# A change to a kernel

A Trainium2 kernel in raw Bass. Each change is traced through the code before it is run; then its result is given, and at the end why.

## The inputs

The reference program's inputs, by name, type and shape:

~~~text
x: float32 [4, 64, 256]
ctx_1024: float32 [4, 1024, 256]
L0_xattn_Wq: float32 [256, 1024]
L0_xattn_Wk: float32 [256, 1024]
L0_xattn_Wv: float32 [256, 1024]
L0_xattn_Wo: float32 [1024, 256]
L0_xattn_bo: float32 [256]
L0_attn_Wq: float32 [256, 256]
L0_attn_Wk: float32 [256, 256]
L0_attn_Wv: float32 [256, 256]
L0_attn_rel_bias_table: float32 [1023, 16]
L0_attn_ln_gamma: float32 [256]
L0_attn_ln_beta: float32 [256]
L0_ffn_Wq: float32 [16, 256, 16]
L0_ffn_Wk: float32 [16, 256, 16]
L0_ffn_Wv: float32 [16, 256, 16]
L0_ffn_gate_W: float32 [256, 8]
L0_ffn_W1: float32 [8, 256, 1024]
L0_ffn_b1: float32 [8, 1024]
L0_ffn_W2: float32 [8, 1024, 256]
L0_ffn_b2: float32 [8, 256]
L0_ffn_ln1_g: float32 [256]
L0_ffn_ln1_b: float32 [256]
L0_ffn_ln2_g: float32 [256]
L0_ffn_ln2_b: float32 [256]
~~~

## The kernel

This version passes the check below. Parts that the changes do not touch are left out, as marked.

~~~python
from contextlib import ExitStack
import concourse.bass as bass
from concourse import mybir
P = 128
ALU = mybir.AluOpType
ACT = mybir.ActivationFunctionType
F32 = mybir.dt.float32
F32R = mybir.dt.float32r
BF16 = mybir.dt.bfloat16
U32 = mybir.dt.uint32
AX_X = mybir.AxisListType.X
EPS = 1e-5
def perceiver_block(nc, a, out):
    NB, NQ, D = a["x"].shape
    NC_ = a["ctx"].shape[1]
    NT = NB * NQ // P
    KD = D // P
    NH = 16
    INNER = a["xattn_Wq"].shape[1]
    DH = INNER // NH
    NPAIR = NH // 2
    HD = D // NH
    HC = P // HD
    JT = NC_ // P
    ROWS = 512
    TG = ROWS // P
    GB = NH * NQ // ROWS
    NG = GB * NB
    NE, _, FF = a["W1"].shape
    FT = FF // P
    TOK = NB * NQ
    XSCALE = float(DH) ** -0.5
    SSCALE = float(D) ** -0.5
    HEADS_G = ROWS // NQ
    assert (NT, KD, NPAIR, JT, TG, GB, FT, TOK) == (2, 2, 8, 8, 4, 2, 8, 256)
    ctx = ExitStack()
    with ctx:
        def sem(name):
            return ctx.enter_context(nc.semaphore(name))
        def halves(name):
            return [sem(f"{name}_{t}") for t in range(NT)]
        def sb(stack, name, shape, dt=F32):
            return stack.enter_context(nc.sbuf_tensor(name, shape, dt))
        S = ctx.enter_context(nc.psum_tensor("S", [P, 4, 512], F32))
        T = ctx.enter_context(nc.psum_tensor("T", [P, 2, 512], F32))
        U = ctx.enter_context(nc.psum_tensor("U", [P, 2, 512], F32))
# ... lines 47 to 49 left out
        ident = sb(ctx, "ident", [P, P])
        ident_bf = sb(ctx, "ident_bf", [P, P], BF16)
        headmask = sb(ctx, "headmask", [P, HC])
        causal = sb(ctx, "causal", [P, NQ])
        causal_bf = sb(ctx, "causal_bf", [P, NQ], BF16)
# ... lines 55 to 67 left out
        b2 = sb(ctx, "b2", [NE, D])
# ... lines 69 to 72 left out
        cT = sb(ctx, "cT", [NE, TOK])
# ... lines 74 to 81 left out
        WkT = sb(ra, "WkT", [P, NPAIR, D])
# ... lines 83 to 85 left out
        ctxT_raw = sb(ra, "ctxT_raw", [P, KD, NC_])
        ctx_raw = sb(ra, "ctx_raw", [P, JT // 2, D])
        pT_hi = sb(ra, "pT_hi", [P, 4, ROWS], F32R)
        pT_lo = sb(ra, "pT_lo", [P, 4, ROWS], F32R)
        Wq = sb(ra, "Wq", [P, KD, INNER])
        Qblk = sb(ra, "Qblk", [P, NB, NPAIR, 2, NQ])
        UT = sb(ra, "UT", [P, KD, NH, TOK])
        Wv = Wq
        OT = Qblk[:, :, :, :, :].rearrange("p b h c q -> p (b h c q)")[:, 0:NPAIR * TOK].rearrange(
# ... lines 95 to 101 left out
        E = sb(rd, "E", [P, NT, NH, NQ])
        PT = sb(rd, "PT", [P, NT, NPAIR, P])
# ... lines 104 to 109 left out
        h32 = sb(rc, "h32", [P, 4, 2, TOK])
        Wraw = [None, None]
        Wraw[0] = sb(rc, "Wraw_0", [P, 2, KD * FF])
        y = sb(rc, "y", [P, NT, D])
        xin = sb(rc, "xin", [P, NT, D])
        fin = sb(rc, "fin", [P, NT, D])
        acc = sb(rc, "acc", [P, NT, D])
        yT = sb(rc, "yT", [P, KD, TOK])
        yT_hi = sb(rc, "yT_hi", [P, KD, TOK], F32R)
        yT_lo = sb(rc, "yT_lo", [P, KD, TOK], F32R)
        Wraw[1] = sb(rc, "Wraw_1", [P, 2, KD * FF])
        Whi = sb(rc, "Whi", [P, 2, 2, KD * FF], F32R)
        Wlo = sb(rc, "Wlo", [P, 2, 2, KD * FF], F32R)
        rc.close()
        in_x = sem("in_x")
        in_ident = sem("in_ident")
        in_const = sem("in_const")
        in_Wq = sem("in_Wq")
        in_WkT = sem("in_WkT")
        in_vec = sem("in_vec")
        in_ctxT = sem("in_ctxT")
        in_ctx = sem("in_ctx")
        in_Wv = sem("in_Wv")
        in_Wo = sem("in_Wo")
        in_later = sem("in_later")
        in_W1 = [sem(f"in_W1_{i}") for i in range(2)]
        in_W2 = [sem(f"in_W2_{i}") for i in range(2)]
        stored = sem("stored")
        qblk_zero = sem("qblk_zero")
        q_mm = sem("q_mm")
        q_a = sem("q_a")
        q_v = sem("q_v")
# ... lines 142 to 151 left out
        inv_ok = sem("inv_ok")
        norm_ok = sem("norm_ok")
        tr_ok = sem("tr_ok")
        pT_hi_ok = sem("pT_hi_ok")
# ... lines 156 to 168 left out
        rstd_ok = sem("rstd_ok")
# ... lines 170 to 194 left out
        cbf_ok = sem("cbf_ok")
# ... lines 196 to 203 left out
        cT_ok = sem("cT_ok")
        b2_mm = sem("b2_mm")
# ... lines 206 to 212 left out
        last_mm = sem("last_mm")
        acc_ok = sem("acc_ok")
        res_ok = sem("res_ok")
        fin_ok = sem("fin_ok")
        def f(t):
            return t.bitcast(F32)
        def bc(t, dim, n):
            t = t.unsqueeze(dim)
            return t.broadcast_to([*t.shape[:dim], n, *t.shape[dim + 1:]])
        ctx_v = a["ctx"].rearrange("b (j p) d -> b p j d", p=P)
        ctxT_v = a["ctxT"].rearrange("b (k p) n -> b p k n", p=P)
        W1_v = a["W1"].rearrange("e (k p) f -> e p k f", p=P)
        W2_v = a["W2"].rearrange("e (f p) d -> e p f d", p=P)
        x_v = a["x"].rearrange("b q d -> (b q) d").rearrange("(t p) d -> p t d", p=P)
        out_v = out.rearrange("b q d -> (b q) d").rearrange("(t p) d -> p t d", p=P)
        block = ctx.enter_context(nc.Block())
        @block.sync
        def _(sp):
            sp.dma_start(xr[:, :, :], x_v).then_inc(in_x, 16)
            sp.dma_start(ident[:, :], a["ident"]).then_inc(in_ident, 16)
            for dst, name in ((headmask, "headmask"), (causal, "causal"), (iota8, "iota8")):
                sp.dma_start(dst[:, :], a[name]).then_inc(in_const, 16)
            sp.dma_start(Wq[:, :, :], a["xattn_Wq"].rearrange("(k p) n -> p k n", p=P)).then_inc(in_Wq, 16)
            sp.dma_start(WkT[:, :, :], a["xattn_WkT"].rearrange("(r p) d -> p r d", p=P)).then_inc(in_WkT, 16)
            sp.dma_start(ctxT_raw[:, :, :], ctxT_v[0]).then_inc(in_ctxT, 16)
            sp.dma_start(ctx_raw[:, :, :], ctx_v[0][:, 0:JT // 2, :]).then_inc(in_ctx, 16)
            for i, name in enumerate(("bo", "gamma", "beta", "g1", "b1n", "g2", "b2n")):
                sp.dma_start(vec[:, i, :], a[name].partition_broadcast(P)).then_inc(in_vec, 16)
            sp.wait_ge(q_mm, 4)
            sp.dma_start(Wv[:, :, :], a["xattn_Wv"].rearrange("(k p) n -> p k n", p=P)).then_inc(in_Wv, 16)
            for s in range(2):
                for i, name in enumerate(("q", "k", "v")):
                    sp.dma_start(self_w[:, s, i, :, :],
                                 a[f"self{s}_{name}"].rearrange("(k p) n -> p k n", p=P)).then_inc(in_later, 16)
            sp.dma_start(gate[:, :, :], a["gate"].rearrange("(k p) n -> p k n", p=P)).then_inc(in_later, 16)
            sp.dma_start(b1T[:, :, :], a["b1"].rearrange("p (e f) -> p e f", e=NE)).then_inc(in_later, 16)
            sp.dma_start(b2[:, :], a["b2"]).then_inc(in_later, 16)
            sp.dma_start(biasT[:, :, :], a["biasT"]).then_inc(in_later, 16)
            sp.wait_ge(ctx_lo_ok, JT // 2)
            sp.dma_start(ctx_raw[:, :, :], ctx_v[0][:, JT // 2:JT, :]).then_inc(in_ctx, 16)
            with sp.Fori(0, NB - 1) as b:
                sp.wait_ge(ctxT_lo_ok, b * 4 + 4)
                sp.dma_start(ctxT_raw[:, :, :], ctxT_v[bass.ds(b + 1, 1)].rearrange("o p k n -> p (o k) n")
                             ).then_inc(in_ctxT, 16)
                for half in range(2):
                    sp.wait_ge(ctx_lo_ok, b * JT + JT + half * (JT // 2))
                    sp.dma_start(ctx_raw[:, :, :],
                                 ctx_v[bass.ds(b + 1, 1), :, half * (JT // 2):(half + 1) * (JT // 2), :].rearrange(
                                     "o p j d -> p (o j) d")).then_inc(in_ctx, 16)
            sp.wait_ge(ctxT_lo_ok, 4 * NB)
            sp.dma_start(Wo, a["xattn_Wo"].rearrange("(r p) d -> p r d", p=P)).then_inc(in_Wo, 16)
            def load_expert(i, e, m):
                src = (W1_v, W2_v)[m]
                src = src[e] if isinstance(e, int) else src[bass.ds(e, 1)].rearrange("o p k n -> p (o k) n")
                sp.dma_start(Wraw[i][:, m, :].rearrange("p (k n) -> p k n", k=(KD, FT)[m]), src
                             ).then_inc((in_W1, in_W2)[m][i], 16)
            sp.wait_ge(tr_ok, (NG - 1) * JT)
            for m in range(2):
                load_expert(0, 0, m)
            sp.wait_ge(wo_mm[0], 1)
            sp.wait_ge(wo_mm[1], 1)
            for m in range(2):
                load_expert(1, 1, m)
            with sp.Fori(0, NE // 2 - 1) as turn:
                e = turn * 2
                for i in range(2):
                    sp.wait_ge(w_lo_ok, (e + i) * 8 + 4)
                    load_expert(i, e + (i + 2), 0)
                    sp.wait_ge(w_lo_ok, (e + i) * 8 + 8)
                    load_expert(i, e + (i + 2), 1)
            for t in range(NT):
                sp.wait_ge(fin_ok, t + 1)
                sp.dma_start(out_v[:, t, :], fin[:, t, :]).then_inc(stored, 16)
            sp.wait_ge(stored, 16 * NT)
        @block.tensor
        def _(pe):
            mm = nc.tensor.matmul
            def passes3(dst, l_hi, l_lo, r_hi, r_lo, start, stop):
                mm(dst, l_hi, r_hi, start=start, stop=False)
                mm(dst, l_hi, r_lo, start=False, stop=False)
                return mm(dst, l_lo, r_hi, start=False, stop=stop)
            def transpose_rows(t, src, dst, ready):
                for k in range(KD):
                    last = nc.tensor.transpose(dst[:, k * P:(k + 1) * P], src[:, t, k * P:(k + 1) * P], ident[:, :])
                last.then_inc(ready, 1)
            def absorbed_query(g, b, par):
                for k in range(KD):
                    for r in range(TG):
                        pair = TG * g + r
                        last = mm(S[:, 2 * par + k, r * P:(r + 1) * P], WkT[:, pair, k * P:(k + 1) * P],
                                  Qblk[:, b, pair, :, :] if isinstance(b, int) else
                                  Qblk[:, bass.ds(b, 1), pair, :, :].rearrange("p o c q -> p (o c) q"),
                                  start=True, stop=True)
                last.then_inc(qp_mm, 1)
            def scores(gp, r, par, half):
                for k in range(KD):
                    last = passes3(S[:, 2 * par + half, :], qp_hi[:, gp, k, r * P:(r + 1) * P],
                                   qp_lo[:, gp, k, r * P:(r + 1) * P],
                                   ctxT_hi[:, k, half * 512:(half + 1) * 512],
                                   ctxT_lo[:, k, half * 512:(half + 1) * 512], k == 0, k == KD - 1)
                if half == 1:
                    last.then_inc(sim_ok, 1)
            def transpose_probs(gp, j):
                for r in range(TG):
                    last = nc.tensor.transpose(T[:, j % 2, r * P:(r + 1) * P], probs[:, gp, r, j * P:(j + 1) * P],
                                               ident[:, :])
                last.then_inc(tr_ok, 1)
            def attend(G, b, j):
                pe.wait_ge(pT_lo_ok, G * JT + (j + 1))
                pe.wait_ge(ctx_lo_ok, b * JT + (j + 1))
                if j == 0:
                    pe.wait_ge(ut_a, G + 1)
                    pe.wait_ge(ut_v, G + 1)
                for k in range(KD):
                    last = passes3(U[:, k, :], ctx_hi[:, j, k * P:(k + 1) * P], ctx_lo[:, j, k * P:(k + 1) * P],
                                   pT_hi[:, j % 4, :], pT_lo[:, j % 4, :], j == 0, j == JT - 1)
                last.then_inc(av_ok, 1)
            def first_slot(G, gp):
                pe.wait_ge(norm_ok, G * TG + TG)
                transpose_probs(gp, 0)
            def group(b, g):
                G = b * GB + g
                gp, nxt, nb = g, 1 - g, b + g
                par = (g + 1) % 2
                transpose_probs(gp, 1)
                absorbed_query(nxt, nb, par)
                attend(G, b, 0)
                transpose_probs(gp, 2)
                attend(G, b, 1)
                for r in range(TG):
                    if r == 0:
                        pe.wait_ge(qp_lo_ok, G + 2)
                        pe.wait_ge(ctxT_lo_ok, nb * 4 + 2)
                    if r >= 2:
                        pe.wait_ge(exp_ok, G * TG + (TG + r - 1))
                    scores(nxt, r, (par + 1 + r) % 2, 0)
                    if r == 0:
                        pe.wait_ge(ctxT_lo_ok, nb * 4 + 4)
                    scores(nxt, r, (par + 1 + r) % 2, 1)
                    transpose_probs(gp, r + 3)
                    attend(G, b, r + 2)
                transpose_probs(gp, 7)
                attend(G, b, 6)
                first_slot(G + 1, nxt)
                attend(G, b, 7)
            pe.wait_ge(in_ident, 16)
            for n in range(10):
                mm(U[:, 0, 0:P], ident[:, :], ident[:, :], start=True, stop=True)
            for t in range(NT):
                pe.wait_ge(xn_ok[t], 1)
                transpose_rows(t, xn, T[:, t, :], xnT_mm[t])
            pe.wait_ge(in_Wq, 16)
            for t in range(NT):
                pe.wait_ge(xnT_ok[t], 1)
            def queries(n):
                for i in range(2):
                    pair = 2 * n + i
                    for k in range(KD):
                        last = mm(query_bank[n][:, i * TOK:(i + 1) * TOK], Wq[:, k, pair * P:(pair + 1) * P],
                                  xnT[:, k, :], start=(k == 0), stop=(k == KD - 1))
                last.then_inc(q_mm, 1)
            queries(0)
            queries(1)
            pe.wait_ge(in_WkT, 16)
            pe.wait_ge(q_a, 2)
            pe.wait_ge(q_v, 2)
            absorbed_query(0, 0, 0)
            queries(2)
            pe.wait_ge(qp_lo_ok, 1)
            pe.wait_ge(ctxT_lo_ok, 2)
            for r in range(TG):
                if r >= 2:
                    pe.wait_ge(exp_ok, r - 1)
                scores(0, r, (1 + r) % 2, 0)
                if r == 0:
                    pe.wait_ge(ctxT_lo_ok, 4)
                scores(0, r, (1 + r) % 2, 1)
            queries(3)
            pe.wait_ge(q_a, 4)
            pe.wait_ge(q_v, 4)
            first_slot(0, 0)
            with pe.Fori(0, NB - 1) as b:
                group(b, 0)
                group(b, 1)
            group(NB - 1, 0)
            def heads_T(t):
                pe.wait_ge(in_Wv, 16)
                pe.wait_ge(ut_a, (t + 1) * NG // 2 + 1)
                pe.wait_ge(ut_v, (t + 1) * NG // 2 + 1)
                for h in range(NH):
                    pair, c = h // 2, h % 2
                    for k in range(KD):
                        last = mm(front[t][c * DH:(c + 1) * DH, pair // 4, (pair % 4) * P:(pair % 4 + 1) * P],
                                  Wv[:, k, h * DH:(h + 1) * DH], UT[:, k, h, t * P:(t + 1) * P],
                                  start=(k == 0), stop=(k == KD - 1))
                    if h % 8 == 7:
                        last.then_inc(o_mm[t], 1)
            def out_product(t):
                pe.wait_ge(in_Wo, 16)
                pe.wait_ge(o_a[t], 1)
                pe.wait_ge(o_v[t], 1)
                for pair in range(NPAIR):
                    last = mm(back[t][:, 0, 0:D], OT[:, pair, t * P:(t + 1) * P], Wo[:, pair, :],
                              start=(pair == 0), stop=(pair == NPAIR - 1))
                last.then_inc(wo_mm[t], 1)
            def rows_T(s, t):
                pe.wait_ge(xn_ok[t], s + 2)
                transpose_rows(t, xn if s == 0 else xin, back[t][:, 1, :], xnT_mm[t])
# ... lines 421 to 433 left out
            def values(s, t):
                for i in range(2):
                    b = 2 * t + i
                    for k in range(KD):
                        for c in range(2):
                            last = mm(front[t][c * NQ:(c + 1) * NQ, 1, i * D:(i + 1) * D],
                                      xnT[:, k, b * NQ:(b + 1) * NQ], self_w[:, s, 2, k, :],
                                      start=(k == 0), stop=(k == KD - 1), skip_group_check=True)
                last.then_inc(v_mm[t], 1)
            def self_scores(s, t):
                pe.wait_ge(sq_ok[t], s + 1)
                for c in range(KD):
                    pe.wait_ge((kb_v, kb_a)[c][t], s + 1)
                    if s == 1:
                        pe.wait_ge(cbf_ok, 1)
                        mm(back[t][:, c, :], ident_bf[:, :], bc(causal_bf[:, :], 1, HC), start=True, stop=False,
                           skip_group_check=True)
# ... lines 451 to 455 left out
            def transpose_exps(s, t):
                for c in range(KD):
                    if c == 1:
                        pe.wait_ge(vb_a[t], s + 1)
                        pe.wait_ge(vb_v[t], s + 1)
                    pe.wait_ge(sexp_ok[t], KD * s + c + 1)
                    for r in range(4):
                        pair = 4 * c + r
                        last = nc.tensor.transpose(front[t][:, c, r * P:(r + 1) * P],
                                                   E[:, t, 2 * pair:2 * pair + 2, :], ident[:, :])
                    last.then_inc(str_mm[t], 1)
            def times_v(t, n, c, weights):
                for i in range(2):
                    for pair in range(4 * c, 4 * c + 4):
                        w = slice(pair * 2 * (HD + 1), (pair + 1) * 2 * (HD + 1))
                        last = mm(back[t][i * NQ:(i + 1) * NQ, n, w], weights(i, pair),
                                  Vblk[:, 2 * t + i, pair, :, :], start=True, stop=True, skip_group_check=True)
                return last
            def bias_product(t):
                times_v(t, 1, 0, lambda i, pair: biasT[:, pair, :])
                times_v(t, 1, 1, lambda i, pair: biasT[:, pair, :]).then_inc(bv_mm[t], 1)
            def self_out(s, t):
                for c in range(KD):
                    pe.wait_ge((pt_a, pt_v)[c][t], s + 1)
                    last = times_v(t, 0, c, lambda i, pair: PT[:, t, pair, i * NQ:(i + 1) * NQ])
                last.then_inc(ao_mm[t], 1)
            def y_T(t):
                pe.wait_ge(y_ok[t], 1)
                transpose_rows(t, y, back[t][:, 1, :], yT_mm)
            G = NG - 1
            transpose_probs(1, 1)
            heads_T(0)
            attend(G, NB - 1, 0)
            transpose_probs(1, 2)
            attend(G, NB - 1, 1)
            transpose_probs(1, 3)
            attend(G, NB - 1, 2)
            out_product(0)
            transpose_probs(1, 4)
# ... lines 495 to 519 left out
            self_out(0, 1)
            values(1, 0)
            self_scores(1, 0)
            rows_T(1, 1)
            queries_keys(1, 1)
            values(1, 1)
            transpose_exps(1, 0)
            self_scores(1, 1)
            self_out(1, 0)
            transpose_exps(1, 1)
            self_out(1, 1)
            y_T(0)
            y_T(1)
            def hidden(e, i, f2):
                if f2 == 0:
                    pe.wait_ge(w_lo_ok, e * 8 + 4)
                if not isinstance(e, int) or e > 0:
                    pe.wait_ge(relu_ok, (e - 1) * 4 + (f2 + 1))
                for ft in (2 * f2, 2 * f2 + 1):
                    for k in range(KD):
                        w = slice(k * FF + ft * P, k * FF + (ft + 1) * P)
                        last = passes3(S[:, f2, (ft % 2) * TOK:(ft % 2 + 1) * TOK], Whi[:, i, 0, w], Wlo[:, i, 0, w],
                                       yT_hi[:, k, :], yT_lo[:, k, :], k == 0, k == KD - 1)
                last.then_inc(h_mm, 1)
            def expert_half(e, i, f2, t):
                pe.wait_ge(h_lo_ok, e * 4 + (f2 + 1))
                if f2 == 0:
                    pe.wait_ge(w_lo_ok, e * 8 + 8)
                    pe.wait_ge(acc_ok, e * NT + NT)
                for ft in (2 * f2, 2 * f2 + 1):
                    w = slice(ft * D, (ft + 1) * D)
                    l_hi = hT_hi[:, i, ft, t * P:(t + 1) * P]
                    l_lo = hT_lo[:, i, ft, t * P:(t + 1) * P]
                    last = passes3((T, U)[i][:, t, 0:D], l_hi, l_lo, Whi[:, i, 1, w], Wlo[:, i, 1, w],
                                   ft == 0, ft == FT - 1)
                return last
            def expert_out(e, i, f2):
                for t in range(NT):
                    last = expert_half(e, i, f2, t)
                last.then_inc(eo_mm, 1)
# ... lines 560 to 563 left out
            for t in range(NT):
                for k in range(KD):
                    last = mm(U[:, t, 0:NE], yT[:, k, t * P:(t + 1) * P], gate[:, k, :],
                              start=(k == 0), stop=(k == KD - 1))
                last.then_inc(lg_mm, 1)
            hidden(0, 0, 2)
            hidden(0, 0, 3)
            with pe.Fori(0, NE // 2 - 1) as turn:
                e = turn * 2
                for f2 in range(4):
# ... lines 574 to 577 left out
                    hidden(e + 2, 0, f2)
                    expert_out(e + 1, 1, f2)
            for f2 in range(4):
                hidden(NE - 1, 1, f2)
                expert_out(NE - 2, 0, f2)
            pe.wait_ge(cw_ok, NT)
            pe.wait_ge(relu_ok, NE * 4)
            for t in range(NT):
                last = nc.tensor.transpose(S[0:NE, 0, t * P:(t + 1) * P], cw[:, t, :], ident[:, :])
            last.then_inc(cT_mm, 1)
            for f2 in range(4):
                last = expert_half(NE - 1, 1, f2, 0)
            last.then_inc(last_mm, 1)
            pe.wait_ge(cT_ok, 1)
            for t in range(NT):
                last = mm(S[:, 1, t * D:(t + 1) * D], cT[:, t * P:(t + 1) * P], b2[:, :], start=True, stop=True)
            last.then_inc(b2_mm, 1)
            for f2 in range(4):
                last = expert_half(NE - 1, 1, f2, 1)
            last.then_inc(last_mm, 1)
        @block.scalar
        def _(act):
            def copy(dst, src, scale=1.0):
                return nc.scalar.activation(dst, src, ACT.Copy, scale=scale)
            def rows_T(stage, t, src):
                act.wait_ge(xnT_mm[t], stage + 1)
                copy(xnT[:, :, t * P:(t + 1) * P],
                     src[:, 0:D].rearrange("p (k q) -> p k q", k=KD)).then_inc(xnT_ok[t], 1)
            act.sem_inc(ut_a, 1)
# ... lines 607 to 609 left out
            def queries(n):
                act.wait_ge(q_mm, n + 1)
                copy(Qblk[0:DH, :, 2 * n:2 * n + 2, 0, :].rearrange("p b r q -> p r b q"),
                     query_bank[n][0:DH, :].rearrange("p (r b q) -> p r b q", r=2, b=NB)).then_inc(q_a, 1)
            for n in range(2):
                queries(n)
            def split_query(G, gp, par):
                act.wait_ge(qp_mm, G + 1)
                copy(qp_hi[:, gp, :, :], S[:, 2 * par:2 * par + 2, :], XSCALE).then_inc(qp_hi_ok, 1)
            def split_ctxT(b, pieces=range(4)):
                act.wait_ge(in_ctxT, b * 16 + 16)
                if not isinstance(b, int) or b > 0:
                    act.wait_ge(sim_ok, b * (GB * TG))
                for n in pieces:
                    k, c = n % 2, n // 2
                    copy(ctxT_hi[:, k, c * 512:(c + 1) * 512],
                         ctxT_raw[:, k, c * 512:(c + 1) * 512]).then_inc(ctxT_hi_ok, 1)
            def exponentials(G, gp, r, par):
                act.wait_ge(max_ok, G * TG + (r + 1))
                nc.scalar.activation(probs[:, gp, r, :], S[:, 2 * par:2 * par + 2, :].rearrange("p a n -> p (a n)"),
                                     ACT.Exp, bias=negmax[:, gp, r:r + 1],
                                     accum_out=rowsum[:, gp, r:r + 1]).then_inc(exp_ok, 1)
            def split_probs(G, j):
                act.wait_ge(tr_ok, G * JT + (j + 1))
                copy(pT_hi[:, j % 4, :], T[:, j % 2, :]).then_inc(pT_hi_ok, 1)
            def group(b, g):
                G = b * GB + g
                nxt = 1 - g
                par = (g + 1) % 2
                split_probs(G, 1)
                if g == 1:
                    split_ctxT(b + 1, range(2))
                split_query(G + 1, nxt, par)
                if g == 1:
                    split_ctxT(b + 1, range(2, 4))
                split_probs(G, 2)
                for r in range(TG):
                    split_probs(G, r + 3)
                    exponentials(G + 1, nxt, r, (par + 1 + r) % 2)
                split_probs(G, 7)
                split_probs(G + 1, 0)
                act.wait_ge(av_ok, G * JT + JT)
                copy(UT[:, 0, g * HEADS_G:(g + 1) * HEADS_G,
                        b * NQ:(b + 1) * NQ] if isinstance(b, int) else
                     UT[:, 0, g * HEADS_G:(g + 1) * HEADS_G, bass.ds(b * NQ, NQ)],
                     U[:, 0, :].rearrange("p (h q) -> p h q", h=HEADS_G)).then_inc(ut_a, 1)
# ... lines 656 to 667 left out
            def heads_T(t):
                act.wait_ge(o_mm[t], 1)
                copy(OT[:, 0:4, t * P:(t + 1) * P],
                     front[t][:, 0, :].rearrange("p (r t) -> p r t", r=4)).then_inc(o_a[t], 1)
# ... lines 672 to 684 left out
            def query_T(s, t):
                act.wait_ge(qk_mm[t], s + 1)
                copy(qT[:, :, t * P:(t + 1) * P],
                     front[t][:, 0, 0:TOK].rearrange("p (c t) -> p c t", c=KD)).then_inc(sq_ok[t], 1)
            def keys(s, t):
                for h in range(HC):
                    last = copy(kblk[:, 1, 2 * t:2 * t + 2, h, :],
                                front[t][:, 0, 2 * P:3 * P].rearrange("p (b q) -> p b q", b=2), headmask[:, h:h + 1])
                last.then_inc(kb_a[t], 1)
            def values(s, t):
                act.wait_ge(v_mm[t], s + 1)
                act.wait_ge(vzero, 3)
                copy(Vblk[0:NQ, 2 * t:2 * t + 2, :, 0, 0:HD],
                     front[t][0:NQ, 1, :].rearrange("p (b r c e) -> p b r c e", b=2, r=NPAIR, c=2)[:, :, :, 0, :]
                     ).then_inc(vb_a[t], 1)
            def self_exp(s, t):
                for c in range(KD):
                    w = slice(c * HC, (c + 1) * HC)
                    act.wait_ge(shift_ok[t], KD * s + c + 1)
                    nc.scalar.activation(E[:, t, w, :], E[:, t, w, :], ACT.Exp, scale=SSCALE).then_inc(sexp_ok[t], 1)
            def exps_T(s, t):
                act.wait_ge(str_mm[t], KD * s + 1)
                copy(PT[:, t, 0:4, :], front[t][:, 0, :].rearrange("p (r q) -> p r q", r=4)).then_inc(pt_a[t], 1)
            G = NG - 1
# ... lines 709 to 717 left out
            values(0, 0)
            act.wait_ge(av_ok, G * JT + JT)
            copy(UT[:, 0, HEADS_G:2 * HEADS_G, (NB - 1) * NQ:NB * NQ],
                 U[:, 0, :].rearrange("p (h q) -> p h q", h=HEADS_G)).then_inc(ut_a, 1)
# ... lines 722 to 746 left out
            def relu(e, i, f2):
                act.wait_ge(h_mm, e * 4 + (f2 + 1))
                if not isinstance(e, int) or e > 0:
                    act.wait_ge(h_lo_ok, (e - 1) * 4 + (f2 + 1))
                for c in range(2):
                    ft = 2 * f2 + c
                    bias = b1T[:, e, ft:ft + 1] if isinstance(e, int) else b1T[:, bass.ds(e, 1), ft]
                    last = nc.scalar.activation(h32[:, f2, c, :], S[:, f2, c * TOK:(c + 1) * TOK], ACT.Relu,
                                                bias=bias)
                last.then_inc(relu_ok, 1)
# ... lines 757 to 781 left out
            act.wait_ge(cT_mm, 1)
            copy(cT[:, :], S[0:NE, 0, 0:TOK]).then_inc(cT_ok, 1)
        @block.vector
        def _(dve):
            count = [0]
            def link(ins):
                count[0] += 1
                ins.then_inc(chain, 1)
                dve.wait_ge(chain, count[0])
            sub = ALU.subtract
            def statistics(t, src):
                link(nc.vector.bn_stats(stats[:, t, :], src))
                link(nc.vector.bn_aggr(mv[:, t, 0:2], stats[:, t, :]))
                nc.vector.tensor_scalar(mv[:, t, 2:3], mv[:, t, 1:2], EPS, None, ALU.add).then_inc(mv_ok, 1)
            def centred(n, t, src, dst):
                dve.wait_ge(rstd_ok, n + 1)
                return nc.vector.tensor_scalar(dst, src, mv[:, t, 0:1], rstd[:, t:t + 1], sub, ALU.mult)
            def scaled_residual(n, t, src, scale, dst):
                link(nc.vector.scalar_tensor_tensor(out=src, in0=src, scalar=mv[:, t, 0:1], in1=scale, op0=sub,
                                                    op1=ALU.mult))
                dve.wait_ge(rstd_ok, n + 1)
                return nc.vector.scalar_tensor_tensor(out=dst, in0=src, scalar=rstd[:, t:t + 1], in1=xb[:, t, :],
                                                      op0=ALU.mult, op1=ALU.add)
            dve.sem_inc(ut_v, 1)
            dve.wait_ge(in_x, 16)
            for t in range(NT):
                statistics(t, xr[:, t, :])
            for t in range(NT):
                centred(t, t, xr[:, t, :], xn[:, t, :]).then_inc(xn_ok[t], 1)
            dve.wait_ge(in_const, 48)
            nc.vector.tensor_copy(ident_bf[:, :], ident[:, :])
            nc.vector.tensor_copy(causal_bf[:, :], causal[:, :]).then_inc(cbf_ok, 1)
            def split_ctxT(b, pieces=range(4)):
                for n in pieces:
                    k, c = n % 2, n // 2
                    w = slice(c * 512, (c + 1) * 512)
                    dve.wait_ge(ctxT_hi_ok, b * 4 + (n + 1))
                    nc.vector.tensor_tensor(ctxT_lo[:, k, w], ctxT_raw[:, k, w], f(ctxT_hi[:, k, w]),
                                            sub).then_inc(ctxT_lo_ok, 1)
            dve.wait_ge(qblk_zero, 1)
            def queries(n):
                dve.wait_ge(q_mm, n + 1)
                nc.vector.tensor_copy(Qblk[DH:P, :, 2 * n:2 * n + 2, 1, :].rearrange("p b r q -> p r b q"),
                                      query_bank[n][DH:P, :].rearrange("p (r b q) -> p r b q", r=2, b=NB)
                                      ).then_inc(q_v, 1)
            def split_query(G, gp, par):
                dve.wait_ge(qp_hi_ok, G + 1)
                nc.vector.scalar_tensor_tensor(out=qp_lo[:, gp, :, :], in0=S[:, 2 * par:2 * par + 2, :],
                                               scalar=XSCALE, in1=f(qp_hi[:, gp, :, :]), op0=ALU.mult,
                                               op1=sub).then_inc(qp_lo_ok, 1)
            def row_max(G, gp, r, par):
                dve.wait_ge(sim_ok, G * TG + (r + 1))
                nc.vector.tensor_reduce(out=negmax[:, gp, r:r + 1],
                                        in_=S[:, 2 * par:2 * par + 2, :].rearrange("p a n -> p (a n)"),
                                        axis=AX_X, op=ALU.max, negate=True).then_inc(max_ok, 1)
            def row_scale(G, gp, r):
                dve.wait_ge(exp_ok, G * TG + (r + 1))
                nc.vector.reciprocal(rowinv[:, gp, r:r + 1], rowsum[:, gp, r:r + 1]).then_inc(inv_ok, 1)
                dve.wait_ge(inv_ok, G * TG + (r + 1))
                nc.vector.tensor_scalar(probs[:, gp, r, :], probs[:, gp, r, :], rowinv[:, gp, r:r + 1], None,
                                        ALU.mult).then_inc(norm_ok, 1)
            def split_probs(G, j):
                dve.wait_ge(pT_hi_ok, G * JT + (j + 1))
                nc.vector.tensor_tensor(pT_lo[:, j % 4, :], T[:, j % 2, :], f(pT_hi[:, j % 4, :]),
                                        sub).then_inc(pT_lo_ok, 1)
            def group(b, g):
                G = b * GB + g
                nxt = 1 - g
                par = (g + 1) % 2
                split_probs(G, 1)
                if g == 1:
                    split_ctxT(b + 1, range(2))
                split_query(G + 1, nxt, par)
                if g == 1:
                    split_ctxT(b + 1, range(2, 4))
                split_probs(G, 2)
                for r in range(TG):
                    row_max(G + 1, nxt, r, (par + 1 + r) % 2)
                    split_probs(G, r + 3)
                    row_scale(G + 1, nxt, r)
                split_probs(G, 7)
                split_probs(G + 1, 0)
                dve.wait_ge(av_ok, G * JT + JT)
                nc.vector.tensor_copy(UT[:, 1, g * HEADS_G:(g + 1) * HEADS_G,
                                         b * NQ:(b + 1) * NQ] if isinstance(b, int) else
                                      UT[:, 1, g * HEADS_G:(g + 1) * HEADS_G, bass.ds(b * NQ, NQ)],
                                      U[:, 1, :].rearrange("p (h q) -> p h q", h=HEADS_G)).then_inc(ut_v, 1)
            queries(0)
            queries(1)
            split_ctxT(0, range(2))
            split_query(0, 0, 0)
            split_ctxT(0, range(2, 4))
            queries(2)
            row_max(0, 0, 0, 1)
            for r in range(1, TG):
                row_max(0, 0, r, (1 + r) % 2)
                row_scale(0, 0, r - 1)
            row_scale(0, 0, TG - 1)
            queries(3)
            split_probs(0, 0)
            with dve.Fori(0, NB - 1) as b:
                group(b, 0)
                group(b, 1)
            group(NB - 1, 0)
            def heads_T(t):
                dve.wait_ge(o_mm[t], 2)
                nc.vector.tensor_copy(OT[:, 4:8, t * P:(t + 1) * P],
                                      front[t][:, 1, :].rearrange("p (r t) -> p r t", r=4)).then_inc(o_v[t], 1)
            def first_residual(t):
                dve.wait_ge(xb_ok, NT)
                dve.wait_ge(wo_mm[t], 1)
                link(nc.vector.tensor_tensor(xr[:, t, :], back[t][:, 0, 0:D], xb[:, t, :], ALU.add))
                statistics(t, xr[:, t, :])
            def keys(s, t):
                dve.wait_ge(qk_mm[t], s + 1)
                nc.vector.tensor_tensor(kblk[:, 0, 2 * t:2 * t + 2, :, :],
                                        bc(back[t][:, 0, 0:P].rearrange("p (b q) -> p b q", b=2), 2, HC),
                                        bc(bc(headmask[:, :], 1, 2), 3, NQ), ALU.mult).then_inc(kb_v[t], 1)
            def values(s, t):
                dve.wait_ge(v_mm[t], s + 1)
                dve.wait_ge(vzero, 3)
                nc.vector.tensor_copy(
                    Vblk[NQ:P, 2 * t:2 * t + 2, :, 1, 0:HD],
                    front[t][NQ:P, 1, :].rearrange("p (b r c e) -> p b r c e", b=2, r=NPAIR, c=2)[:, :, :, 1, :]
                ).then_inc(vb_v[t], 1)
            def shift(s, t):
                for c in range(KD):
                    w = slice(c * HC, (c + 1) * HC)
                    dve.wait_ge(sc_mm[t], KD * s + c + 1)
                    sc = back[t][:, c, :].rearrange("p (h j) -> p h j", h=HC)
                    link(nc.vector.tensor_reduce(out=nm[:, t, w], in_=sc, axis=AX_X, op=ALU.max))
                    nc.vector.tensor_tensor(E[:, t, w, :], sc, bc(nm[:, t, w], 2, NQ), sub).then_inc(shift_ok[t], 1)
            def exps_T(s, t):
                dve.wait_ge(str_mm[t], KD * s + 2)
                nc.vector.tensor_copy(PT[:, t, 4:8, :],
                                      front[t][:, 1, :].rearrange("p (r q) -> p r q", r=4)).then_inc(pt_v[t], 1)
            def heads_out(s, t):
                dve.wait_ge(ao_mm[t], s + 1)
                heads = back[t][:, 0, 0:NH * (HD + 1)].rearrange("p (h e) -> p h e", h=NH)
                rows = xn[:, t, :].rearrange("p (h e) -> p h e", h=NH)
                link(nc.vector.reciprocal(ri[:, t, :], heads[:, :, HD]))
                link(nc.vector.tensor_tensor(rows, heads[:, :, 0:HD], bc(ri[:, t, :], 2, HD), ALU.mult))
                if s == 0:
                    dve.wait_ge(bv_mm[t], 1)
                    link(nc.vector.tensor_tensor(rows, back[t][:, 1, 0:NH * (HD + 1)].rearrange(
                        "p (h e) -> p h e", h=NH)[:, :, 0:HD], rows, ALU.add))
                statistics(t, xn[:, t, :])
            def second_residual(n, t):
                dve.wait_ge(xbeta_ok[t], 1)
                link(scaled_residual(n, t, xn[:, t, :], vec[:, 1, :], xr[:, t, :]))
                statistics(t, xr[:, t, :])
                centred(n + 1, t, xr[:, t, :], xin[:, t, :]).then_inc(xn_ok[t], 1)
            def moe_input(n, t):
                dve.wait_ge(xb1_ok[t], 1)
                scaled_residual(n, t, xn[:, t, :], vec[:, 3, :], y[:, t, :]).then_inc(y_ok[t], 1)
            G = NG - 1
# ... lines 938 to 948 left out
            values(0, 0)
            dve.wait_ge(av_ok, G * JT + JT)
            nc.vector.tensor_copy(UT[:, 1, HEADS_G:2 * HEADS_G, (NB - 1) * NQ:NB * NQ],
                                  U[:, 1, :].rearrange("p (h q) -> p h q", h=HEADS_G)).then_inc(ut_v, 1)
# ... lines 953 to 982 left out
            def split_weights(e, i, m):
                for n in range(4):
                    w = slice(n * 512, (n + 1) * 512)
                    dve.wait_ge(w_hi_ok, e * 8 + (4 * m + n + 1))
                    nc.vector.tensor_tensor(Wlo[:, i, m, w], Wraw[i][:, m, w], f(Whi[:, i, m, w]),
                                            sub).then_inc(w_lo_ok, 1)
            def split_hidden(e, i, f2):
                dve.wait_ge(h_hi_ok, e * 4 + (f2 + 1))
                nc.vector.tensor_tensor(hT_lo[:, i, 2 * f2:2 * f2 + 2, :], h32[:, f2, :, :],
                                        f(hT_hi[:, i, 2 * f2:2 * f2 + 2, :]), sub).then_inc(h_lo_ok, 1)
            def combine(e, i):
                dve.wait_ge(eo_mm, e * 4 + 4)
                dve.wait_ge(acc_ok, e * NT + 2 * NT)
                for t in range(NT):
                    c = cw[:, t, e:e + 1] if isinstance(e, int) else cw[:, t, bass.ds(e, 1)]
                    nc.vector.scalar_tensor_tensor(out=acc[:, t, :], in0=(T, U)[i][:, t, 0:D], scalar=c,
                                                   in1=acc[:, t, :], op0=ALU.mult, op1=ALU.add).then_inc(acc_ok, 1)
            split_hidden(0, 0, 0)
            split_hidden(0, 0, 1)
# ... lines 1002 to 1011 left out
            for t in range(NT):
                dve.wait_ge(gexp_ok, t + 1)
                ex, w12, idx = small[:, t, 1, 0:1], small[:, t, 4, :], small[:, t, 3, :]
                link(nc.vector.tensor_scalar(small[:, t, 5, 0:1], ex, 1.0, None, ALU.add))
                link(nc.vector.reciprocal(w12[:, 0:1], small[:, t, 5, 0:1]))
                link(nc.vector.tensor_tensor(w12[:, 1:2], ex, w12[:, 0:1], ALU.mult))
                for n in range(2):
                    link(nc.vector.tensor_scalar(small[:, t, 6 + n, :], iota8[:, :], idx[:, n:n + 1],
                                                 w12[:, n:n + 1], ALU.is_equal, ALU.mult))
                nc.vector.tensor_tensor(cw[:, t, :], small[:, t, 6, :], small[:, t, 7, :], ALU.add).then_inc(cw_ok, 1)
            dve.wait_ge(cw_ok, NT)
            with dve.Fori(0, NE // 2 - 1) as turn:
                e = turn * 2
                for i in range(2):
                    for f2 in range(4):
                        split_hidden(e + (i + 1), 1 - i, f2)
                        if f2 == 0:
                            split_weights(e + (i + 2), i, 0)
                    split_weights(e + (i + 2), i, 1)
                    combine(e + i, i)
            for f2 in range(4):
                split_hidden(NE - 1, 1, f2)
            combine(NE - 2, 0)
            dve.wait_ge(res_ok, NT)
            for t in range(NT):
                dve.wait_ge(last_mm, t + 1)
                dve.wait_ge(acc_ok, NT * (NE - 1) + 2 * NT)
                link(nc.vector.scalar_tensor_tensor(out=acc[:, t, :], in0=U[:, t, 0:D], scalar=cw[:, t, NE - 1:NE],
                                                    in1=acc[:, t, :], op0=ALU.mult, op1=ALU.add))
                dve.wait_ge(b2_mm, 1)
                link(nc.vector.tensor_tensor(acc[:, t, :], S[:, 1, t * D:(t + 1) * D], acc[:, t, :], ALU.add))
                statistics(t, acc[:, t, :])
                scaled_residual(5 * NT + t, t, acc[:, t, :], vec[:, 5, :], fin[:, t, :]).then_inc(fin_ok, 1)
        @block.gpsimd
        def _(pool):
            count = [0]
            def link(ins):
                count[0] += 1
                ins.then_inc(pchain, 1)
                pool.wait_ge(pchain, count[0])
            calls = [0]
            def inverse_deviation(t):
                pool.wait_ge(mv_ok, calls[0] + 1)
                nc.gpsimd.tensor_tensor(rstd[:, t:t + 1], mv[:, t, 2:3], pw[:, :], ALU.pow).then_inc(rstd_ok, 1)
                calls[0] += 1
            nc.gpsimd.memset(pw[:, :], -0.5).then_inc(power_ok, 1)
# ... lines 1058 to 1061 left out
            def split_ctx(b):
                for j in range(JT):
                    jr = j % (JT // 2)
                    if jr == 0:
                        pool.wait_ge(in_ctx, b * 32 + (16 + 32 * j // JT))
                    if b > 0:
                        pool.wait_ge(av_ok, b * (GB * JT) + (j + 1 - JT))
                    nc.gpsimd.tensor_scalar(ctx_hi[:, j, :], ctx_raw[:, jr, :], 1.0, 1.0, ALU.mult,
                                            ALU.mult).then_inc(ctx_hi_ok, 1)
                    pool.wait_ge(ctx_hi_ok, b * JT + (j + 1))
                    nc.gpsimd.tensor_tensor(ctx_lo[:, j, :], ctx_raw[:, jr, :], f(ctx_hi[:, j, :]),
                                            ALU.subtract).then_inc(ctx_lo_ok, 1)
# ... lines 1074 to 1076 left out
            for t in range(NT):
                nc.gpsimd.tensor_tensor(xb[:, t, :], xr[:, t, :], vec[:, 0, :], ALU.add).then_inc(xb_ok, 1)
            def split_weights(e, m, pieces=range(4)):
                for n in pieces:
                    w = slice(n * 512, (n + 1) * 512)
                    pool.wait_ge(w_hi_ok, e * 8 + m * 4 + n + 1)
                    nc.gpsimd.tensor_tensor(Wlo[:, e, m, w], Wraw[e][:, m, w], f(Whi[:, e, m, w]),
                                            ALU.subtract).then_inc(w_lo_ok, 1)
            pool.wait_ge(sim_ok, NG * TG)
            nc.gpsimd.memset(Vblk[:, :, :, :, :], 0.0).then_inc(vzero, 1)
            pool.wait_ge(vzero, 1)
# ... lines 1088 to 1090 left out
            for t in range(NT):
                inverse_deviation(t)
                pool.wait_ge(xn_ok[t], 2)
                nc.gpsimd.tensor_tensor(xb[:, t, :], xr[:, t, :], vec[:, 2, :], ALU.add).then_inc(xbeta_ok[t], 1)
            pool.wait_ge(wo_mm[1], 1)
            nc.gpsimd.memset(acc[:, :, :], 0.0).then_inc(acc_ok, 2 * NT)
            for t in range(NT):
                inverse_deviation(t)
                inverse_deviation(t)
                pool.wait_ge(xn_ok[t], 3)
                nc.gpsimd.tensor_tensor(xb[:, t, :], xin[:, t, :], vec[:, 4, :], ALU.add).then_inc(xb1_ok[t], 1)
                split_weights(0, t)
            inverse_deviation(0)
# ... lines 1104 to 1106 left out
            def split_hidden(e, i, f2):
                pool.wait_ge(relu_ok, e * 4 + (f2 + 1))
                if e >= 2:
                    pool.wait_ge(eo_mm, (e - 2) * 4 + (f2 + 1))
                nc.gpsimd.tensor_scalar(hT_hi[:, i, 2 * f2:2 * f2 + 2, :], h32[:, f2, :, :], 1.0, 1.0, ALU.mult,
                                        ALU.mult).then_inc(h_hi_ok, 1)
# ... lines 1113 to 1117 left out
            for t in range(NT):
                pool.wait_ge(y_ok[t], 1)
                link(nc.gpsimd.tensor_tensor(xb[:, t, :], xr[:, t, :], y[:, t, :], ALU.add))
                nc.gpsimd.tensor_tensor(xb[:, t, :], xb[:, t, :], vec[:, 6, :], ALU.add).then_inc(res_ok, 1)
            for t in range(NT):
                inverse_deviation(t)
def _layouts(np, x, ctx_1024, L0_xattn_Wq, L0_xattn_Wk, L0_xattn_Wv, L0_xattn_Wo, L0_xattn_bo, L0_attn_Wq,
# ... lines 1125 to 1136 left out
    return {
# ... lines 1138 to 1148 left out
        "iota8": np.tile(np.arange(ne, dtype=np.float32), (128, 1)),
    }
def kernel(**inputs):
# ... lines 1152 to 1158 left out
    for name, v in laid.items():
        arrays[f"in_{name}"] = v
        args[name] = nc.dram_tensor(f"in_{name}", v.shape, mybir.dt.from_np(v.dtype), kind="ExternalInput").ap()
    out = nc.dram_tensor("out_x", laid["x"].shape, F32, kind="ExternalOutput").ap()
# ... lines 1163 to 1166 left out
~~~

## The check

Each version is built for the chip and then run in the instruction-level simulator with its race detector on. The run must end, and the outputs must be finite and agree with the reference within bounds. A version can fail by a data race, a semaphore race, a deadlock, NaN or inf, wrong values, a read of memory that it has not written, or a refusal by the build. The simulator fills memory that was never written with NaN and refuses most reads of bytes that still belong to an earlier tile.

## Change 1, to the kernel above

~~~diff
--- before.py
+++ after.py
@@ -230,12 +230,16 @@
         def _(sp):
             sp.dma_start(xr[:, :, :], x_v).then_inc(in_x, 16)
             sp.dma_start(ident[:, :], a["ident"]).then_inc(in_ident, 16)
+            Wq_v = a["xattn_Wq"].rearrange("(k p) n -> p k n", p=P)
+            WkT_v = a["xattn_WkT"].rearrange("(r p) d -> p r d", p=P)
+            sp.dma_start(Wq[:, :, 0:TG * P], Wq_v[:, :, 0:TG * P]).then_inc(in_Wq, 16)
+            sp.dma_start(WkT[:, 0:TG, :], WkT_v[:, 0:TG, :]).then_inc(in_WkT, 16)
+            sp.dma_start(Wq[:, :, TG * P:2 * TG * P], Wq_v[:, :, TG * P:2 * TG * P]).then_inc(in_Wq, 16)
+            sp.dma_start(ctxT_raw[:, :, :], ctxT_v[0]).then_inc(in_ctxT, 16)
+            sp.dma_start(ctx_raw[:, :, :], ctx_v[0][:, 0:JT // 2, :]).then_inc(in_ctx, 16)
+            sp.dma_start(WkT[:, TG:2 * TG, :], WkT_v[:, TG:2 * TG, :]).then_inc(in_WkT, 16)
             for dst, name in ((headmask, "headmask"), (causal, "causal"), (iota8, "iota8")):
                 sp.dma_start(dst[:, :], a[name]).then_inc(in_const, 16)
-            sp.dma_start(Wq[:, :, :], a["xattn_Wq"].rearrange("(k p) n -> p k n", p=P)).then_inc(in_Wq, 16)
-            sp.dma_start(WkT[:, :, :], a["xattn_WkT"].rearrange("(r p) d -> p r d", p=P)).then_inc(in_WkT, 16)
-            sp.dma_start(ctxT_raw[:, :, :], ctxT_v[0]).then_inc(in_ctxT, 16)
-            sp.dma_start(ctx_raw[:, :, :], ctx_v[0][:, 0:JT // 2, :]).then_inc(in_ctx, 16)
             for i, name in enumerate(("bo", "gamma", "beta", "g1", "b1n", "g2", "b2n")):
                 sp.dma_start(vec[:, i, :], a[name].partition_broadcast(P)).then_inc(in_vec, 16)
             sp.wait_ge(q_mm, 4)
@@ -312,8 +316,10 @@
                                    ctxT_lo[:, k, half * 512:(half + 1) * 512], k == 0, k == KD - 1)
                 if half == 1:
                     last.then_inc(sim_ok, 1)
-            def transpose_probs(gp, j):
+            def transpose_probs(gp, j, normalised=None):
                 for r in range(TG):
+                    if normalised is not None:
+                        pe.wait_ge(norm_ok, normalised + (r + 1))
                     last = nc.tensor.transpose(T[:, j % 2, r * P:(r + 1) * P], probs[:, gp, r, j * P:(j + 1) * P],
                                                ident[:, :])
                 last.then_inc(tr_ok, 1)
@@ -327,9 +333,6 @@
                     last = passes3(U[:, k, :], ctx_hi[:, j, k * P:(k + 1) * P], ctx_lo[:, j, k * P:(k + 1) * P],
                                    pT_hi[:, j % 4, :], pT_lo[:, j % 4, :], j == 0, j == JT - 1)
                 last.then_inc(av_ok, 1)
-            def first_slot(G, gp):
-                pe.wait_ge(norm_ok, G * TG + TG)
-                transpose_probs(gp, 0)
             def group(b, g):
                 G = b * GB + g
                 gp, nxt, nb = g, 1 - g, b + g
@@ -353,10 +356,10 @@
                     attend(G, b, r + 2)
                 transpose_probs(gp, 7)
                 attend(G, b, 6)
-                first_slot(G + 1, nxt)
+                transpose_probs(nxt, 0, G * TG + TG)
                 attend(G, b, 7)
             pe.wait_ge(in_ident, 16)
-            for n in range(10):
+            for n in range(6):
                 mm(U[:, 0, 0:P], ident[:, :], ident[:, :], start=True, stop=True)
             for t in range(NT):
                 pe.wait_ge(xn_ok[t], 1)
@@ -377,6 +380,7 @@
             pe.wait_ge(q_a, 2)
             pe.wait_ge(q_v, 2)
             absorbed_query(0, 0, 0)
+            pe.wait_ge(in_Wq, 32)
             queries(2)
             pe.wait_ge(qp_lo_ok, 1)
             pe.wait_ge(ctxT_lo_ok, 2)
@@ -388,9 +392,10 @@
                     pe.wait_ge(ctxT_lo_ok, 4)
                 scores(0, r, (1 + r) % 2, 1)
             queries(3)
+            pe.wait_ge(in_WkT, 32)
             pe.wait_ge(q_a, 4)
             pe.wait_ge(q_v, 4)
-            first_slot(0, 0)
+            transpose_probs(0, 0, 0)
             with pe.Fori(0, NB - 1) as b:
                 group(b, 0)
                 group(b, 1)
@@ -479,6 +484,9 @@
                     pe.wait_ge((pt_a, pt_v)[c][t], s + 1)
                     last = times_v(t, 0, c, lambda i, pair: PT[:, t, pair, i * NQ:(i + 1) * NQ])
                 last.then_inc(ao_mm[t], 1)
+            def keep_warm(n):
+                for _ in range(n):
+                    mm(S[:, 0, :], ident_bf[:, :], bc(causal_bf[:, :], 1, HC), start=True, stop=True)
             def y_T(t):
                 pe.wait_ge(y_ok[t], 1)
                 transpose_rows(t, y, back[t][:, 1, :], yT_mm)
@@ -529,7 +537,10 @@
             transpose_exps(1, 1)
             self_out(1, 1)
             y_T(0)
+            pe.wait_ge(rstd_ok, 10)
+            keep_warm(3)
             y_T(1)
+            keep_warm(4)
             def hidden(e, i, f2):
                 if f2 == 0:
                     pe.wait_ge(w_lo_ok, e * 8 + 4)
@@ -587,11 +598,13 @@
             last.then_inc(cT_mm, 1)
             for f2 in range(4):
                 last = expert_half(NE - 1, 1, f2, 0)
+                if f2 == 0:
+                    pe.wait_ge(cT_ok, 1)
+                    for t in range(NT):
+                        b2_last = mm(S[:, 1, t * D:(t + 1) * D], cT[:, t * P:(t + 1) * P], b2[:, :],
+                                     start=True, stop=True)
+                    b2_last.then_inc(b2_mm, 1)
             last.then_inc(last_mm, 1)
-            pe.wait_ge(cT_ok, 1)
-            for t in range(NT):
-                last = mm(S[:, 1, t * D:(t + 1) * D], cT[:, t * P:(t + 1) * P], b2[:, :], start=True, stop=True)
-            last.then_inc(b2_mm, 1)
             for f2 in range(4):
                 last = expert_half(NE - 1, 1, f2, 1)
             last.then_inc(last_mm, 1)
@@ -808,9 +821,6 @@
                 statistics(t, xr[:, t, :])
             for t in range(NT):
                 centred(t, t, xr[:, t, :], xn[:, t, :]).then_inc(xn_ok[t], 1)
-            dve.wait_ge(in_const, 48)
-            nc.vector.tensor_copy(ident_bf[:, :], ident[:, :])
-            nc.vector.tensor_copy(causal_bf[:, :], causal[:, :]).then_inc(cbf_ok, 1)
             def split_ctxT(b, pieces=range(4)):
                 for n in pieces:
                     k, c = n % 2, n // 2
@@ -878,6 +888,10 @@
                 row_scale(0, 0, r - 1)
             row_scale(0, 0, TG - 1)
             queries(3)
+            dve.wait_ge(in_ident, 16)
+            dve.wait_ge(in_const, 48)
+            nc.vector.tensor_copy(ident_bf[:, :], ident[:, :])
+            nc.vector.tensor_copy(causal_bf[:, :], causal[:, :]).then_inc(cbf_ok, 1)
             split_probs(0, 0)
             with dve.Fori(0, NB - 1) as b:
                 group(b, 0)
@@ -1032,14 +1046,15 @@
             for f2 in range(4):
                 split_hidden(NE - 1, 1, f2)
             combine(NE - 2, 0)
+            dve.wait_ge(b2_mm, 1)
+            dve.wait_ge(acc_ok, NT * (NE - 1) + 2 * NT)
+            link(nc.vector.tensor_tensor(acc[:, :, :], S[:, 1, :].rearrange("p (t d) -> p t d", t=NT), acc[:, :, :],
+                                         ALU.add))
             dve.wait_ge(res_ok, NT)
             for t in range(NT):
                 dve.wait_ge(last_mm, t + 1)
-                dve.wait_ge(acc_ok, NT * (NE - 1) + 2 * NT)
                 link(nc.vector.scalar_tensor_tensor(out=acc[:, t, :], in0=U[:, t, 0:D], scalar=cw[:, t, NE - 1:NE],
                                                     in1=acc[:, t, :], op0=ALU.mult, op1=ALU.add))
-                dve.wait_ge(b2_mm, 1)
-                link(nc.vector.tensor_tensor(acc[:, t, :], S[:, 1, t * D:(t + 1) * D], acc[:, t, :], ALU.add))
                 statistics(t, acc[:, t, :])
                 scaled_residual(5 * NT + t, t, acc[:, t, :], vec[:, 5, :], fin[:, t, :]).then_inc(fin_ok, 1)
         @block.gpsimd
~~~

### Trace

1. The diff, in its order.
 - SP: `Wq` and `WkT` each load as two half DMAs, on `in_Wq` and `in_WkT`, +16 each. The `ctxT_raw`/`ctx_raw` loads move up and the constants move down.
 - PE: `transpose_probs` gains `normalised`, waiting on `norm_ok` per r, and `first_slot` goes. Writes T bank 0.
 - PE: warm-up matmuls on U bank 0 drop from 10 to 6.
 - PE: new waits `in_Wq` 32 before `queries(2)` and `in_WkT` 32 after `queries(3)`.
 - PE: `keep_warm` writes S bank 0 from `ident_bf` and `causal_bf`, 3 then 4 times, behind `rstd_ok` 10.
 - PE: the `b2` product on S bank 1 moves inside the first `expert_half` series (U bank 0).
 - DVE: the bf16 copies move after `queries(3)`, with a new `in_ident` wait.
 - DVE: the `b2` addition becomes one op over `acc[:, :, :]`, ahead of the last expert's term.

2. Column coverage of the halves. TG*P = 512, so the first `Wq` DMA brings columns 0..511, pairs 0..3. `queries(0)` reads pairs 0,1 and `queries(1)` pairs 2,3. `queries(2)` reads pairs 4,5, columns 512..767, from the second half, and `queries(3)` ends at column 1023. For `WkT`, `absorbed_query(0, 0, 0)` reads pairs 0..3, and the first read of pairs 4..7 is `absorbed_query(1, ...)` in `group(0, 0)`, after `pe.wait_ge(in_WkT, 32)`. The regions match the intended waits.

3. Does the value 16 identify the first half? SP issues `sp.dma_start(Wq[:, :, 0:TG * P], ...).then_inc(in_Wq, 16)`, then the first `WkT` half, then `sp.dma_start(Wq[:, :, TG * P:2 * TG * P], ...).then_inc(in_Wq, 16)`. SP has no wait anywhere among these. Both `Wq` DMAs can be in flight while PE stands at `pe.wait_ge(in_Wq, 16)`. The Trainium skill (DMA: Bandwidth & Descriptors) says that the increments come one by one from up to 16 engines that finish independently, that completion is not FIFO per issuing engine, and that two in-flight DMAs sharing a semaphore can satisfy a wait meant for the first. For instance, 10 increments of the first plus 6 of the second reach 16 with 6 engines' share of columns 0..511 still missing. `queries(0)` would then read unlanded rows.

4. Could an earlier line on PE stop that? Before `in_Wq` 16 PE waits on `in_ident`, `xn_ok[t]` and `xnT_ok[t]`. These rest on `in_x` and `in_ident`, neither of which says anything of `Wq`. Nor is the second DMA held back until a consumer has seen 16. The wait can be met by different increments, and this suspicion stays open as a fault.

5. The same count on `in_WkT`: the first half, then the second `Wq` half, `ctxT_raw`, `ctx_raw`, then the second `WkT` half, again with no SP wait. `pe.wait_ge(in_WkT, 16)` precedes `absorbed_query(0, 0, 0)`. Between them lie three other DMAs, but queue position gives no completion order. A second instance of the same fault.

6. How do the other shared counters behave? `in_const` takes 3 x 16 and DVE waits for 48, the full sum. `in_ctx` reaches 16, and its second DMA sits behind `sp.wait_ge(ctx_lo_ok, JT // 2)`, which needs pool to have passed 16 first. `in_ctxT`'s next load sits behind `ctxT_lo_ok`. So these partial counts are unambiguous, unlike the two new ones. The final waits of 32 on `in_Wq` and `in_WkT` are full sums and sound.

7. `transpose_probs(nxt, 0, G * TG + TG)`: for G=0 it waits 5,6,7,8 on `norm_ok`, and row r is the (r+1)th increment of group G+1. The initial call passes 0, not None, so it waits 1..4. For G=6 it waits 29..32, the total being 8*4=32. T bank 0 was last read for j=6, and `attend(G, b, 6)` waited for `pT_lo_ok` of j=6 before. DVE normalises rows without needing that T write. No cycle appears.

8. Bf16 copies: DVE waits for `in_ident` 16 and `in_const` 48, then writes. The readers on PE are `self_scores(1, ...)` behind `cbf_ok` 1, and `keep_warm` later on the same queue, so both operands exist. `queries(3)` on DVE needs only PE's `q_mm` 4, so the copies do not block it. Other waits on `in_const` may be in lines left out.

9. `keep_warm`: the moving operand is [128, 8, 64], 512 columns, exactly one bank, bf16 on both sides. The `front`/`back` mapping is left out. If S bank 0 is `front[0][:, 0, :]`, its last reader is ACT's `exps_T(1, 0)`, and `self_out(1, 0)` waits `pt_a[0]` at 2. `rstd_ok` 10: printed calls give 2 + 2 + 4 + 1, with the tenth probably in lines 1104 to 1106, and y for t=1 with n=9 already needs 10. `hidden(0, 0, 0)` follows on PE, start flag set, in issue order.

10. `b2` product: S bank 1 was released by `relu_ok` NE*4, while the open accumulation is in U bank 0, so no zero region is shared. `cT_ok` comes from ACT after `cT_mm`, which PE has already signalled. `b2_last` carries `b2_mm`, and `last` still carries `last_mm`. No deadlock.

11. DVE's merged addition: S[:, 1, :] is 512 columns viewed as [P, 2, 256], one PSUM input and one SBUF input, which is legal. `b2_mm` 1 orders it after PE, and `acc_ok` NT*(NE-1)+2*NT covers the last `combine`. `link` holds the following ops. The sum's order changes only by rounding.

12. Weighing: steps 7 to 11 hold on the printed lines. Steps 3 and 5 give two waits at 16 which increments of either of two unordered in-flight DMAs can meet. A detector that models semaphore provenance should object at the start of the kernel, at `in_Wq`. A plain data race on `Wq` is the same defect seen from the memory side and ranks second. The forecast is a semaphore race.

Verdict before the run: it fails with a semaphore race (chance of passing: 6 in 100).

### Result

The version failed with a semaphore race.

~~~text
SemaphoreRace: PE (I-191) waits for semaphore $103 in_Wq >= 16, which can be met by SP (I-54) (incremented it to 16) and also by SP (I-56) (incremented it to 32): on hardware the wait may pass after either.
~~~

## Trying a fix

Steps 3 and 5 found it: PE (I-191) waits for `in_Wq` ($103) >= 16, which SP's I-54 or I-56 can meet. Each second half needs its own semaphore, `in_WkT` likewise; an SP wait between halves would instead stall the queue.

~~~diff
--- before.py
+++ after.py
@@ -126,5 +126,7 @@
         in_const = sem("in_const")
         in_Wq = sem("in_Wq")
+        in_Wq_hi = sem("in_Wq_hi")
         in_WkT = sem("in_WkT")
+        in_WkT_hi = sem("in_WkT_hi")
         in_vec = sem("in_vec")
         in_ctxT = sem("in_ctxT")
@@ -235,8 +237,8 @@
             sp.dma_start(Wq[:, :, 0:TG * P], Wq_v[:, :, 0:TG * P]).then_inc(in_Wq, 16)
             sp.dma_start(WkT[:, 0:TG, :], WkT_v[:, 0:TG, :]).then_inc(in_WkT, 16)
-            sp.dma_start(Wq[:, :, TG * P:2 * TG * P], Wq_v[:, :, TG * P:2 * TG * P]).then_inc(in_Wq, 16)
+            sp.dma_start(Wq[:, :, TG * P:2 * TG * P], Wq_v[:, :, TG * P:2 * TG * P]).then_inc(in_Wq_hi, 16)
             sp.dma_start(ctxT_raw[:, :, :], ctxT_v[0]).then_inc(in_ctxT, 16)
             sp.dma_start(ctx_raw[:, :, :], ctx_v[0][:, 0:JT // 2, :]).then_inc(in_ctx, 16)
-            sp.dma_start(WkT[:, TG:2 * TG, :], WkT_v[:, TG:2 * TG, :]).then_inc(in_WkT, 16)
+            sp.dma_start(WkT[:, TG:2 * TG, :], WkT_v[:, TG:2 * TG, :]).then_inc(in_WkT_hi, 16)
             for dst, name in ((headmask, "headmask"), (causal, "causal"), (iota8, "iota8")):
                 sp.dma_start(dst[:, :], a[name]).then_inc(in_const, 16)
@@ -381,5 +383,5 @@
             pe.wait_ge(q_v, 2)
             absorbed_query(0, 0, 0)
-            pe.wait_ge(in_Wq, 32)
+            pe.wait_ge(in_Wq_hi, 16)
             queries(2)
             pe.wait_ge(qp_lo_ok, 1)
@@ -393,5 +395,5 @@
                 scores(0, r, (1 + r) % 2, 1)
             queries(3)
-            pe.wait_ge(in_WkT, 32)
+            pe.wait_ge(in_WkT_hi, 16)
             pe.wait_ge(q_a, 4)
             pe.wait_ge(q_v, 4)
~~~

Each of the four half loads now has a semaphore that it alone increments, so every wait for 16 names one DMA. `queries(2)` and the first `group` still wait for the second halves. Two more semaphores should fit. The remaining risk is a fault hidden so far: a left-out wait on `in_Wq` or `in_WkT` at 32, a left-out reader of the constants, or a conflict of `keep_warm` on S bank 0. None shows in the printed lines. Chance of passing: 87 in 100.

The patched version passed the check.

The run confirms that separate counts for the four half loads end the semaphore race, and that the forecast's doubts about left-out lines and `keep_warm` were unfounded as far as the check goes; the patched version was not run on a chip. The patch cures the fault and gives up no part or overlap of the change, at the price of two semaphores. The `in_WkT` hunks were not tested alone, so their need is not proven by a run.

## Why change 1 failed

When several DMAs share a semaphore, an increment that a wait does not count is safe only when it is ordered after that wait or after the increments counted. Here SP issues the second half with no wait after the first, so neither order exists. The Trainium skill (DMA: Bandwidth & Descriptors) says that completion does not follow issue order even on one issuing engine, and reports stale partitions on trn2 from two DMAs in flight on one semaphore; this kernel was not run on a chip. Before the change, one DMA per semaphore protected both waits for 16.

The trace in hindsight. Step 3 decided it, and its arithmetic holds: 10 + 6 = 16 leaves 6 engines' share missing. Step 5 named the same fault on `in_WkT`; the message does not mention it, and the patched version removes it with `in_WkT_hi`.

Step 4 is false in one detail: PE's waits on `xnT_ok[t]` come after `pe.wait_ge(in_Wq, 16)`, not before it. Only `in_ident` and `xn_ok[t]` precede it, and the step's conclusion stands.

Step 9 is false in "printed calls give 2 + 2 + 4 + 1". The printed Pool calls before lines 1104 to 1106 give 2 + 4 + 1 = 7, so three of the first ten lie in left-out lines. Its "n=9" and the `front[0]` bank also rest on left-out lines. Step 12 is therefore too strong where it says that steps 7 to 11 hold on the printed lines: step 9 does not.

The pass of the patched version, which keeps the other edits, settles for the check the doubts of steps 7 to 11.

To carry over. When several DMAs share a semaphore and a consumer waits for a partial count, check that each later DMA on that semaphore is ordered after that wait or after the increments that the wait counts. Full sums are sound; partial counts need separate semaphores, or a later issue held back until the consumer's wait is met or the counted increments have arrived, for which a wait on the issuing engine is enough.
